# A change to a kernel

A Trainium2 kernel in raw Bass. Each change is traced through the code before it is run; then its result is given, and at the end why.

## The inputs

From the reference program:

~~~python
kernel_name = 'mk_vit_tower_d2_tok_img256_r4_3d72ec'
~~~

The reference program's inputs, by name, type and shape:

~~~text
x: float32 [64, 1, 64, 64]
L0_tok_W: float32 [64, 64]
L0_tok_b: float32 [64]
L0_attn_w_qkv: float32 [64, 192]
L0_attn_b_qkv: float32 [192]
L0_attn_w_proj: float32 [64, 64]
L0_attn_b_proj: float32 [64]
L0_attn_rel_pos_bias: float32 [8, 127]
L0_ffn_W_gat: float32 [64, 16]
L0_ffn_att_src: float32 [4, 4]
L0_ffn_att_dst: float32 [4, 4]
L0_ffn_b_gat: float32 [16]
L0_ffn_ln_gamma: float32 [16]
L0_ffn_ln_beta: float32 [16]
L0_ffn_W1: float32 [4, 64, 128]
L0_ffn_b1: float32 [4, 128]
L0_ffn_W2: float32 [4, 128, 64]
L0_ffn_b2: float32 [4, 64]
L0_ffn_edge_index: int32 [2, 262144]
L1_attn_Wq: float32 [64, 64]
L1_attn_bq: float32 [64]
L1_attn_Wk: float32 [64, 64]
L1_attn_bk: float32 [64]
L1_attn_Wv: float32 [64, 64]
L1_attn_bv: float32 [64]
L1_attn_Wl: float32 [64, 64]
L1_attn_bl: float32 [64]
L1_attn_gamma: float32 [64]
L1_attn_beta: float32 [64]
L1_ffn_gamma: float32 [64]
L1_ffn_beta: float32 [64]
L1_ffn_Wr: float32 [64, 8]
L1_ffn_br: float32 [8]
L1_ffn_W1: float32 [8, 64, 128]
L1_ffn_b1: float32 [8, 128]
L1_ffn_W2: float32 [8, 128, 64]
L1_ffn_b2: float32 [8, 64]
~~~

## The kernel

This version passes the check below. Parts that the changes do not touch are left out, as marked.

~~~python
from contextlib import ExitStack
import concourse.bass as bass
from concourse import mybir
F32 = mybir.dt.float32
BF16 = mybir.dt.bfloat16
I32 = mybir.dt.int32
ALU = mybir.AluOpType
ACT = mybir.ActivationFunctionType
AX = mybir.AxisListType
P = 128
D = 64
IMG = 64
WIN = 64
M = IMG * WIN
TILES = M // P
# ... lines 16 to 18 left out
E0, E1 = 4, 8
HID = 128
EDGES = 262144
EC = EDGES // P
# ... lines 23 to 25 left out
GCH = 8
CCH = 16
# ... lines 28 to 32 left out
NV = GH * (GE + 1)
# ... lines 34 to 39 left out
def bc(ap, n):
    return ap.unsqueeze(len(ap.shape)).broadcast_to([*ap.shape, n])
# ... lines 42 to 44 left out
class Memory:
    def __init__(self, nc, ctx):
        self.nc, self.ctx = nc, ctx
    def sb(self, name, shape, dt=F32):
        return self.ctx.enter_context(self.nc.sbuf_tensor(name, shape, dt))
    def ps(self, name, shape, dt=F32):
        return self.ctx.enter_context(self.nc.psum_tensor(name, shape, dt))
    def sem(self, name):
        return self.ctx.enter_context(self.nc.semaphore(name))
class Stage:
    def __init__(self, mem):
        self.nc, self.sem, self.ctx = mem.nc, mem.sem, ExitStack()
        m = Memory(mem.nc, self.ctx)
        self.sb, self.ps = m.sb, m.ps
# ... lines 59 to 62 left out
def allocate_constants(mem, a, k):
    k.ident = mem.sb("ident", [P, P])
# ... lines 65 to 69 left out
    k.att_src = mem.sb("att_src", [P, GH * GE])
    k.att_dst = mem.sb("att_dst", [P, GH * GE])
    k.b_gat = mem.sb("b_gat", [P, GH * GE])
    k.ln_gamma = mem.sb("ln_gamma", [P, GH * GE])
# ... lines 74 to 80 stand in the diff
    k.affine = mem.sb("moe1_affine", [D, 2])
    k.wr = mem.sb("moe1_wr", [D + 1, E1])
    k.eps = mem.sb("eps", [P, 1])
    k.headmask = mem.sb("headmask", [P, 2, NH])
    k.iota_lo = mem.sb("iota_lo", [P, P])
    k.lower = mem.sb("lower", [P, E1, E1])
    k.lower0 = mem.sb("lower0", [P, E0, E0])
    k.zero_mm = mem.sb("zero_mm", [P, 512])
# ... lines 89 to 92 left out
    loads = [
# ... lines 94 to 97 left out
        (k.bn[:, 1:2], a["L1_attn_beta"].rearrange("(p a) -> p a", a=1)),
        (k.affine[:, 0:1], a["L1_ffn_gamma"].rearrange("(p a) -> p a", a=1)),
        (k.affine[:, 1:2], a["L1_ffn_beta"].rearrange("(p a) -> p a", a=1)),
        (k.wr[0:D, :], a["L1_ffn_Wr"]), (k.wr[D:D + 1, :], row(a["L1_ffn_br"])),
# ... lines 102 to 107 stand in the diff
    for n, e in ((0, E0), (1, E1)):
        loads += [
            (k.w1[n][0:D], a[f"L{n}_ffn_W1"].rearrange("e d h -> d e h")),
            (k.w1[n][D:D + 1], a[f"L{n}_ffn_b1"].rearrange("(a e) h -> a e h", a=1)),
            (k.w2[n][:], a[f"L{n}_ffn_W2"].rearrange("e h d -> h e d")),
        ]
    for n, (w, b) in enumerate((("Wq", "bq"), ("Wk", "bk"), ("Wv", "bv"), ("Wl", "bl"))):
        loads += [(k.wl1[0:D, n, :], a[f"L1_attn_{w}"]), (k.wl1[D:D + 1, n, :], row(a[f"L1_attn_{b}"]))]
    return loads
def tokenize(nc, mem, a, k, h, xT_all, sort, loads):
    rows = a["x"].rearrange("b c (i p) w -> (b c i) (p w)", p=8)
# ... lines 119 to 121 left out
    xT = [mem.sb(f"patchT{b}", [D + 1, 1024]) for b in range(2)]
    pT = [mem.ps(f"patchT_ps{b}", [D, 8, P]) for b in range(2)]
    ph = [mem.ps(f"token_ps{b}", [P, 8, D]) for b in range(2)]
    weight_rows, weight_ps = mem.sb("wtok_rows", [D, D]), mem.ps("wtok_ps", [D, D])
    bias_rows, bias_ps = mem.sb("bias_rows", [WIN, NH, WIN]), mem.ps("bias_ps", [P, NH, WIN])
    reverse = mem.sb("reverse", [WIN, 2, WIN])
# ... lines 128 to 135 stand in the diff
        mem.sem(f"patch_{x}") for x in ("cut", "turned", "copied", "mapped", "saved"))
    with nc.Block() as block:
        @block.sync
        def _(sp):
            sp.dma_start(xrow[0][:], rows[0:P, :]).then_inc(loaded[0], 16)
            sp.dma_start(weight_rows[:], a["L0_tok_W"]).then_inc(weight_loaded, 16)
            sp.dma_start(k.wtok[D:D + 1, :], a["L0_tok_b"].rearrange("(a n) -> a n", a=1)).then_inc(weight_loaded, 16)
            sort.load(sp, a["L0_ffn_edge_index"])
            for c in range(1, n):
                sp.dma_start(xrow[c][:], rows[c * P:(c + 1) * P, :]).then_inc(loaded[c], 16)
            sp.dma_start(bias_rows[:], bass.AP(a["L0_attn_rel_pos_bias"].tensor, 0,
# ... lines 147 to 160 stand in the diff
            pool.affine_select(k.ident[:], k.ident[:], [[-1, P]], ALU.not_equal, 1.0, base=0,
                               channel_multiplier=1).then_inc(selected, 1)
            pool.affine_select(reverse[:], reverse[:], [[0, 2], [1, WIN]], ALU.not_equal, 1.0,
                               base=1 - WIN, channel_multiplier=1).then_inc(selected, 1)
            pool.affine_select(k.headmask[:], k.headmask[:], [[-D, 2], [-HD, NH]], ALU.is_ge, 0.0,
                               base=0, channel_multiplier=1).then_inc(selected, 1)
            for t, e in ((k.lower, E1), (k.lower0, E0)):
                pool.affine_select(t[:], t[:], [[1, e], [-1, e]], ALU.is_gt, 0.0, base=0,
                                   channel_multiplier=0).then_inc(selected, 1)
            pool.iota(k.iota_lo[:], [[1, P]], base=0, channel_multiplier=0,
                      allow_small_or_imprecise_dtypes=True).then_inc(selected, 1)
# ... lines 172 to 177 stand in the diff
            pe.wait_ge(weight_loaded, 32)
            pe.transpose(weight_ps[:], weight_rows[:], k.ident[0:D, 0:D]).then_inc(weight_turned, 1)
            for c in range(n):
# ... lines 181 to 184 left out
                for j in range(8):
                    ins = pe.transpose(pT[b][:, j, :], patch[b][:, j, :], k.ident[:])
# ... lines 187 to 190 left out
                elif c == 0:
                    pe.wait_ge(ones, 2)
# ... lines 193 to 197 left out
            pe.wait_ge(selected, 2)
# ... lines 199 to 201 left out
        def _(act):
            for c in range(n):
                act.wait_ge(turned, c + 1)
                if c > 1:
                    act.wait_ge(mapped, c - 1)
                act.activation(xT[c % 2][0:D, :].rearrange("k (s j) -> k s j", j=8),
                               pT[c % 2][:].rearrange("k j s -> k s j"), ACT.Copy).then_inc(copied, 1)
            act.wait_ge(bias_turned, 1)
            act.activation(k.relbias[:], bias_ps[:], ACT.Copy)
        @block.vector
        def _(dve):
            def take(c):
                dve.wait_ge(loaded[c], 16)
                if c > 1:
                    dve.wait_ge(turned, c - 1)
                dve.tensor_copy(patch[c % 2][:].rearrange("s j (p q) -> s j p q", p=8),
                                xrow[c][:].rearrange("s (p j q) -> s j p q", p=8, j=8)).then_inc(cut, 1)
            def save(c):
                dve.wait_ge(mapped, c + 1)
# ... lines 221 to 227 stand in the diff
            take(1)
            sort.form_keys(dve)
            for c in range(n):
                save(c)
# ... lines 232 to 239 stand in the diff
    s, xc, sq, xs, pT, pj = k.ln_s, xn, k.big, k.ln_xs, k.ln_pT, k.ln_pj
    step, centered, squared, summed, rooted, inverted, scaled, turned, evacuated, mapped, saved = k.ln_sems
    N = weight.shape[-1] if weight is not None else 0
    G, n = TILES // 8, TILES // 4
    steps, groups, chunks, projected = call * 2 * G, call * G, call * n, projections * n
    with nc.Block() as block:
        @block.vector
        def _(dve):
            def center(g):
                part = slice(8 * g, 8 * g + 8)
                dve.tensor_reduce(s[:, 0, part], h[:, part, :], AX.X, ALU.add).then_inc(step, 1)
                dve.wait_ge(step, steps + 2 * g + 1)
                dve.tensor_scalar(s[:, 1, part], s[:, 0, part], 1.0 / D, None, ALU.mult).then_inc(step, 1)
# ... lines 253 to 255 left out
            def square_sum(g):
                part = slice(8 * g, 8 * g + 8)
                dve.wait_ge(squared, groups + g + 1)
                dve.tensor_reduce(s[:, 2, part], sq[:, part, :], AX.X, ALU.add).then_inc(summed, 1)
            def invert(g):
                part = slice(8 * g, 8 * g + 8)
                dve.wait_ge(rooted, groups + g + 1)
                dve.reciprocal(s[:, 4, part], s[:, 3, part]).then_inc(inverted, 1)
# ... lines 264 to 277 left out
        def _(pool):
            for c in range(n):
                pool.wait_ge(inverted, groups + c // 2 + 1)
                if c > 1:
                    pool.wait_ge(turned, chunks + c - 1)
                part = slice(4 * c, 4 * c + 4)
                pool.tensor_tensor(xs[c % 2][:], xc[:, part, :], bc(s[:, 4, part], D), ALU.mult)\
                    .then_inc(scaled, 1)
        @block.scalar
        def _(act):
# ... lines 288 to 295 left out
            for g in range(G + 3):
                if g < G:
                    part = slice(8 * g, 8 * g + 8)
                    act.wait_ge(centered, groups + g + 1)
                    act.activation(sq[:, part, :], xc[:, part, :], ACT.Square).then_inc(squared, 1)
                if 0 < g <= G:
                    part = slice(8 * g - 8, 8 * g)
                    act.wait_ge(summed, groups + g)
# ... lines 304 to 329 left out
def window_attention(nc, mem, k, xT, h, sort):
# ... lines 331 to 350 left out
     proj_done, added, zeroed, ones) = (mem.sem("wa_" + x) for x in names)
    n = TILES
    OW = 2 * (HD + 1)
    with nc.Block() as block:
        @block.gpsimd
        def _(pool):
            def take(c, b, first):
                if not first:
                    pool.wait_ge(qkv_done, c - 1)
                pair = xT[:, bass.ts(c, P)].rearrange("d (r s) -> d r s", r=2)
                pool.tensor_copy(xs[b][:], bc_at(pair, 2, 2)).then_inc(x_ready, 1)
# ... lines 362 to 462 left out
        def _(act):
# ... lines 464 to 483 left out
            def turned(c, b, first):
# ... lines 485 to 487 left out
                act.activation(prT[b][:], t_ps[b][:], ACT.Copy).then_inc(probsT_ready, 1)
            def outT(c, b):
                act.wait_ge(o_turned, c + 1)
                act.activation(oT[b][0:D, :], o_ps[b][0:D, 128:256], ACT.Copy).then_inc(oT_ready, 1)
# ... lines 492 to 514 left out
        def _(dve):
# ... lines 516 to 525 left out
            def scale(c, b, first):
# ... lines 527 to 532 left out
                dve.tensor_tensor(o[b][:].rearrange("q (h d) -> q h d", d=HD), out[:, :, 0:HD],
                                  bc(rs[b][:], HD), ALU.mult).then_inc(o_scaled, 1)
            def add(c, b):
                dve.wait_ge(proj_done, c + 1)
                dve.tensor_tensor(h[:, bass.ds(c, 1), :].rearrange("p a d -> p (a d)"),
                                  h[:, bass.ds(c, 1), :].rearrange("p a d -> p (a d)"),
                                  o_ps[b][:, 256:256 + D], ALU.add).then_inc(added, 1)
# ... lines 540 to 542 left out
            for b in range(2):
                for x in range(2):
                    dve.memset(vbd[b][x * WIN:(x + 1) * WIN, :, :, x, HD:HD + 1], 1.0).then_inc(ones, 1)
                dve.memset(oT[b][D:D + 1, :], 1.0).then_inc(ones, 1)
            for b in range(2):
                bias(b, b, True)
            for c in range(n):
                b = c % 2
                sort.merge(dve, MERGES_TOKENS + (len(sort.network) - MERGES_TOKENS) * (c + 1) // n)
                scale(c, b, c < 2)
                if c > 0:
                    add(c - 1, 1 - b)
                if c + 2 < n:
                    bias(c + 2, b, False)
            add(n - 1, 1)
# ... lines 558 to 564 stand in the diff
        self.stat, self.top = mem.sb("edge_stat", [P, 4]), mem.sb("edge_top", [P, 4])
        self.lim = mem.sb("edge_limits", [P, 4], I32)
        self.limits = mem.sb("column_limits", [P, 3], I32)
        self.loaded, self.step = mem.sem("edges_loaded"), mem.sem("sort_step")
        self.counted, self.reduced = mem.sem("classes_counted"), mem.sem("classes_reduced")
        self.network = []
        run = 2
        while run <= EC:
# ... lines 573 to 576 left out
    def load(self, sp, edges):
        edges = edges.rearrange("a (p c) -> a p c", p=P)
        sp.dma_start(self.src[:], edges[0]).then_inc(self.loaded, 16)
        sp.dma_start(self.dst[:], edges[1]).then_inc(self.loaded, 16)
# ... lines 581 to 584 left out
    def form_keys(self, dve):
        A, B, src, dst = self.keys[:], self.other[:], self.src, self.dst
# ... lines 587 to 611 left out
    def find_digits(self, dve):
        A, C = self.keys[:], self.other[:]
        assert self.merges == len(self.network) and self.merges % 2 == 0, "the sorted keys are in their place"
        key, src, dst, lo, hi, stat = self.hi, self.src, self.dst, self.lo, self.hi, self.stat
        dve.wait_ge(self.step, self.done)
        self.after(dve, dve.tensor_scalar(C, A, CLASS_LAST, 0.0, ALU.is_lt, ALU.add, accum_out=stat[:, 0:1]))
        self.after(dve, dve.tensor_scalar(C, A, CLASS_NONE, 0.0, ALU.is_lt, ALU.add, accum_out=stat[:, 1:2]))
        dve.tensor_scalar(stat[:, 2:3], stat[:, 0:1], -1.0, None, ALU.mult).then_inc(self.counted, 1)
# ... lines 620 to 633 left out
            def _(pool):
                pool.wait_ge(self.counted, 1)
                pool.partition_all_reduce(top[:, 0:3], self.stat[:, 0:3], P, bass.bass_isa.ReduceOp.max)\
                    .then_inc(self.reduced, 1)
            @block.vector
            def _(dve):
                def after(ins):
                    self.after(dve, ins)
                dve.wait_ge(self.reduced, 1)
                after(dve.tensor_scalar(lim[:, 0:1], top[:, 0:1], -1.0, None, ALU.add))
                after(dve.tensor_scalar(lim[:, 1:2], top[:, 1:2], float(2 * CCH - 1), None, ALU.add))
                after(dve.tensor_scalar(lim[:, 2:3], top[:, 2:3], -1.0, float(EC - 1), ALU.mult, ALU.min))
                sh = (2 * GCH).bit_length() - 1
                after(dve.tensor_scalar(lim[:, 0:1], lim[:, 0:1], sh, None, ALU.arith_shift_right))
                sh = (2 * CCH).bit_length() - 1
                after(dve.tensor_scalar(lim[:, 1:3], lim[:, 1:3], sh, None, ALU.arith_shift_right))
                after(dve.tensor_scalar(limits[:, 0:1], lim[:, 0:1], float(EXPERT_PAIRS), None, ALU.max))
                after(dve.tensor_scalar(lim[:, 2:3], lim[:, 2:3],
                                        float(EC // (2 * CCH) - COUNT_PAIRS - 1), None, ALU.min))
                after(dve.tensor_tensor(lim[:, 3:4], lim[:, 1:2], lim[:, 2:3], ALU.subtract))
                after(dve.tensor_scalar(limits[:, 1:2], lim[:, 3:4],
                                        float(COUNT_PAIRS + 1), None, ALU.max))
                after(dve.tensor_copy(limits[:, 2:3], lim[:, 2:3]))
def graph_router(nc, mem, a, k, hg, sort, xT, ys, gates):
    W = GH * GE
    srow, drow = mem.sb("src_rows", [P, TILES, NSRC]), mem.sb("dst_rows", [P, TILES, NDST])
# ... lines 660 to 669 left out
        mem.sem(x) for x in ("src_rows_ready", "dst_rows_ready", "src_max_ready", "src_top_ready"))
    src_stored, last_loaded, dst_stored = mem.sem("src_rows_stored"), mem.sem("last_row_loaded"), mem.sem("dst_rows_stored")
    self_shift, last_shift, self_exp, last_exp = (
        mem.sem(x) for x in ("self_shifted", "last_shifted", "self_exp", "last_exp"))
# ... lines 674 to 677 left out
        def _(dve):
            done = 0
            def after(ins):
                nonlocal done
                ins.then_inc(step, 1)
                done += 1
                dve.wait_ge(step, done)
            after(dve.tensor_tensor(prod[:], hg[:], bc_at(k.att_src[:], 1, TILES), ALU.mult))
            dve.tensor_copy(srow[:, :, 0:W], hg[:]).then_inc(src_ready, 1)
            dve.tensor_reduce(sview, prod[:].rearrange("p t (h e) -> p t h e", e=GE), AX.X,
                              ALU.add).then_inc(src_ready, 1)
            dve.wait_ge(src_ready, 2)
            dve.tensor_reduce(mx[:], sview.rearrange("p t h -> p h t"), AX.X, ALU.max).then_inc(max_ready, 1)
            after(dve.tensor_tensor(prod[:], hg[:], bc_at(k.att_dst[:], 1, TILES), ALU.mult))
            after(dve.tensor_reduce(dview, prod[:].rearrange("p t (h e) -> p t h e", e=GE), AX.X, ALU.add))
            dve.wait_ge(top_ready, 1)
            after(dve.tensor_tensor(e[:, 0], dview, bc_at(top[:], 1, TILES), ALU.add))
            dve.scalar_tensor_tensor(mview, e[:, 0], 0.2, e[:, 0], ALU.mult, ALU.max).then_inc(dst_ready, 1)
            dve.wait_ge(dst_ready, 1)
        @block.gpsimd
        def _(pool):
            pool.wait_ge(max_ready, 1)
            pool.partition_all_reduce(top[:], mx[:], P, bass.bass_isa.ReduceOp.max).then_inc(top_ready, 1)
        @block.sync
        def _(sp):
            sp.wait_ge(src_ready, 2)
            sp.dma_start(srow_dram.rearrange("(t p) f -> p t f", p=P), srow[:]).then_inc(src_stored, 16)
            sp.wait_ge(src_stored, 16)
            sp.dma_start(last[:], bass.AP(srow_dram.tensor, (M - 1) * NSRC, [[0, P], [1, NSRC]]))\
              .then_inc(last_loaded, 16)
            sp.wait_ge(dst_ready, 1)
            sp.dma_start(drow_dram.rearrange("(t p) f -> p t f", p=P), drow[:]).then_inc(dst_stored, 16)
            sp.wait_ge(dst_stored, 16)
# ... lines 711 to 716 left out
    spread = [loop.sb(f"edge_spread{b}", [P, GCH, TILES, NV]) for b in range(2)]
    si, di = ([loop.sb(f"edge_{x}_index{b}", [P, GCH], I32) for b in range(2)] for x in ("src", "dst"))
    clo = [loop.sb(f"count_onehot_lo{b}", [P, CCH, P], BF16) for b in range(2)]
    chi = [loop.sb(f"count_onehot_hi{b}", [P, CCH, TILES], BF16) for b in range(2)]
    hs = [loop.sb(f"moe0_hidden{b}", [P, 512]) for b in range(2)]
# ... lines 722 to 725 left out
    acc = mem.ps("edge_acc", [P, 2, 512])
    HALF = TILES // 2 * NV
    count_acc = acc[:, 0, HALF:HALF + TILES]
    h_ps = [mem.ps(f"moe0_h_ps{b}", [P, 512]) for b in range(2)]
    y_ps = [mem.ps(f"moe0_y_ps{b}", [P, 512]) for b in range(2)]
    (index_ready, olo_ready, ohi_ready, added, leaky, shifted, exp_done, weighted, spread_ready, used,
     summed) = (mem.sem("edge_" + x) for x in (
         "index_ready", "olo_ready", "ohi_ready", "added", "leaky", "shifted", "exp_done", "weighted",
         "spread_ready", "used", "summed"))
    clo_ready, chi_ready, counted = (mem.sem("count_" + x) for x in ("lo_ready", "hi_ready", "used"))
    h_done, gelu_done, y_done, y_saved = (mem.sem("moe0_" + x) for x in ("h_done", "gelu_done", "y_done", "y_saved"))
    gathered = [mem.sem(f"edge_gathered{b}") for b in range(2)]
    PAIRS = EC // (2 * GCH)
    CPAIRS = EC // (2 * CCH)
    w1, w2 = k.w1[0], k.w2[0]
    with nc.Block() as block:
        @block.vector
        def _(dve):
# ... lines 744 to 749 left out
            def chunk(c, b, first, turn):
                dve.wait_ge(gathered[b], turn)
                dve.tensor_tensor(ee[b][:, 0], gs[b][:, :, W:NSRC], gd[b][:, :, 0:GH], ALU.add).then_inc(added, 1)
                dve.wait_ge(added, c + 1)
# ... lines 754 to 756 left out
                dve.tensor_tensor(ee[b][:, 0], ee[b][:, 1], gd[b][:, :, GH:NDST], ALU.subtract).then_inc(shifted, 1)
                dve.wait_ge(exp_done, c + 1)
                dve.tensor_tensor(val[b][:, :, :, 0:GE], gs[b][:, :, 0:W].rearrange("p c (h e) -> p c h e", e=GE),
                                  bc(val[b][:, :, :, GE], GE), ALU.mult).then_inc(weighted, 1)
# ... lines 761 to 764 left out
                dve.tensor_tensor(ohi[b][:], bc_at(iota[:, 0:TILES], 1, GCH),
                                  bc(sort.hi[:, bass.ts(c, GCH)], TILES), ALU.is_equal).then_inc(ohi_ready, 1)
                dve.wait_ge(weighted, c + 1)
                dve.wait_ge(ohi_ready, c + 1)
                dve.tensor_tensor(spread[b][:], bc_at(val[b][:].rearrange("p c h e -> p c (h e)"), 2, TILES),
                                  bc(ohi[b][:], NV), ALU.mult).then_inc(spread_ready, 1)
            def count(pair):
                column = nc.s_assert_within(at + pair, 0, CPAIRS - 1)
                for q in range(2):
                    c = 2 * pair + q
                    dve.wait_ge(counted, c + 1)
                    part = bass.ds(column * (2 * CCH) + q * CCH, CCH)
                    dve.tensor_tensor(clo[q][:], bc_at(iota_row, 1, CCH), bc(sort.last_lo[:, part], P),
                                      ALU.is_equal).then_inc(clo_ready, 1)
                    dve.tensor_tensor(chi[q][:], bc_at(iota[:, 0:TILES], 1, CCH),
                                      bc(sort.last_hi[:, part], TILES), ALU.is_equal).then_inc(chi_ready, 1)
            def save(i, e):
                dve.wait_ge(y_done, 4 * i + e + 1)
# ... lines 783 to 790 left out
            dve.tensor_tensor(e[:, 0], e[:, 1], mview, ALU.subtract).then_inc(self_shift, 1)
# ... lines 792 to 795 left out
            dve.tensor_tensor(e[:, 1], e[:, 2], mview, ALU.subtract).then_inc(last_shift, 1)
# ... lines 797 to 814 left out
            with dve.Fori(EXPERT_PAIRS, n + 1) as i:
                for b in range(2):
                    chunk(2 * i + b, b, False, 256 * i + 256)
            with dve.Fori(COUNT_PAIRS, m) as i:
                count(i)
        @block.gpsimd
        def _(pool):
# ... lines 822 to 829 stand in the diff
                    pool.indirect_dma_start(gs[b][:, j, :], None, srow_dram,
                                            bass.IndirectOffsetOnAxis(si[b][:, j:j + 1], axis=0))\
                        .then_inc(gathered[b], 16)
                    pool.indirect_dma_start(gd[b][:, j, :], None, drow_dram,
                                            bass.IndirectOffsetOnAxis(di[b][:, j:j + 1], axis=0))\
                        .then_inc(gathered[b], 16)
            pool.wait_ge(dst_stored, 16)
            n = pool.value_load(sort.limits[0:1, 0:1], min_val=EXPERT_PAIRS, max_val=PAIRS - 1)
            gather(0, 0, True)
            gather(1, 1, True)
            with pool.Fori(1, n + 1) as i:
                for b in range(2):
                    gather(2 * i + b, b, False)
        @block.scalar
        def _(act):
# ... lines 845 to 872 stand in the diff
                pe.wait_ge(olo_ready, c + 1)
                pe.wait_ge(spread_ready, c + 1)
                for j in range(GCH):
                    rows = spread[b][:, j].rearrange("p t v -> p (t v)")
                    for half in range(2):
                        ins = pe.matmul(acc[:, half, 0:HALF], olo[b][:, j, :],
                                        rows[:, half * HALF:(half + 1) * HALF], start=False, stop=False,
# ... lines 880 to 889 left out
            def experts(i, two, first):
                for x in two:
                    if not first:
                        pe.wait_ge(gelu_done, 4 * i + x - 1)
                    pe.matmul(h_ps[x % 2][:], w1[:, x, :], xT[:, bass.ts(i, 512)]).then_inc(h_done, 1)
                for x in two:
                    pe.wait_ge(gelu_done, 4 * i + x + 1)
                    if not first:
                        pe.wait_ge(y_saved, 4 * i + x - 1)
                    for t in range(4):
                        ins = pe.matmul(y_ps[x % 2][:, t * D:(t + 1) * D], hs[x % 2][:, t * P:(t + 1) * P],
                                        w2[:, x, :])
                    ins.then_inc(y_done, 1)
            n = pe.value_load(sort.limits[0:1, 0:1], min_val=EXPERT_PAIRS, max_val=PAIRS - 1)
            m = pe.value_load(sort.limits[0:1, 1:2], min_val=COUNT_PAIRS + 1, max_val=CPAIRS)
            pe.sem_inc(counted, 2)
# ... lines 906 to 925 left out
            ins.then_inc(summed, 1)
# ... lines 927 to 931 left out
    centered, squared, var_ready, std_ready = (
        mem.sem(f"agg_{x}") for x in ("centered", "squared", "var_ready", "std_ready"))
    fstep = mem.sem("agg_step")
    with nc.Block() as block:
        @block.vector
        def _(dve):
# ... lines 938 to 947 left out
            for half in range(2):
                part = own[:, half * 16:(half + 1) * 16].rearrange("p t h e -> p (t h e)")
# ... lines 950 to 957 left out
            dve.tensor_tensor(nrm[:], agg[:], bc(st[:, 1], W), ALU.subtract).then_inc(centered, 1)
# ... lines 959 to 968 left out
        def _(act):
            act.wait_ge(centered, 1)
            act.activation(sq[:], nrm[:], ACT.Square).then_inc(squared, 1)
            act.wait_ge(var_ready, 1)
            act.activation(st[:, 3], st[:, 2], ACT.Sqrt, bias=k.eps[:, 0:1], scale=1.0 / W).then_inc(std_ready, 1)
    choose(nc, mem, k.lower0, E0, scores, gates, "moe0")
def choose(nc, mem, lower, E, scores, gates, name):
# ... lines 976 to 978 left out
    step, shifted, exp_done = (mem.sem(f"{name}_choose_{x}") for x in ("step", "shifted", "exp_done"))
    with nc.Block() as block:
        @block.vector
        def _(dve):
# ... lines 983 to 989 left out
            dve.tensor_tensor(z[:], scores[:], bc(s[:, 0], E), ALU.subtract).then_inc(shifted, 1)
# ... lines 991 to 1004 left out
        def _(act):
            act.wait_ge(shifted, 1)
            act.activation(z[:], z[:], ACT.Exp).then_inc(exp_done, 1)
def combine(nc, mem, ys, gates, h):
    parts = {"vector": slice(0, 20), "gpsimd": slice(20, TILES)}
    added, scaled = ({e: mem.sem(f"combine_{e}_{x}") for e in parts} for x in ("added", "scaled"))
    def total(eng, name):
        part = parts[name]
        for e in range(E0):
            y = ys[e][:, part, :]
            eng.tensor_tensor(y, y, bc(gates[:, part, e], D), ALU.mult).then_inc(scaled[name], 1)
        for e in range(E0):
            eng.wait_ge(scaled[name], e + 1)
            if e:
                eng.wait_ge(added[name], e)
            eng.tensor_tensor(h[:, part, :], h[:, part, :], ys[e][:, part, :], ALU.add).then_inc(added[name], 1)
    with nc.Block() as block:
        @block.vector
        def _(dve):
            total(dve, "vector")
# ... lines 1025 to 1114 stand in the diff
    v = [mem.sb(f"ia_v{b}", [WIN, 8, D]) for b in range(2)]
    sc = [mem.sb(f"ia_scores{b}", [P, 4, WIN]) for b in range(2)]
    ex = [mem.sb(f"ia_exp{b}", [P, 4, WIN]) for b in range(2)]
    pr = [mem.sb(f"ia_probs{b}", [P, 4, WIN]) for b in range(2)]
# ... lines 1119 to 1121 left out
    qk_ps = [mem.ps(f"ia_qk_ps{b}", [P, 512]) for b in range(2)]
    v_ps = [mem.ps(f"ia_v_ps{b}", [D, 512]) for b in range(2)]
# ... lines 1124 to 1128 left out
    (x_ready, qk_done, v_done, qk_ready, v_ready, scores_done, max_done, shifted, exp_done, sum_done, rsum_done,
     probs_done, turned, probsT_ready, o_done, oT_ready, y_done, y_saved, counted, ones) = (
         mem.sem("ia_" + x) for x in names)
# ... lines 1132 to 1142 left out
    with nc.Block() as block:
        @block.gpsimd
        def _(pool):
            def take(c, b, first):
                if not first:
                    pool.wait_ge(v_done, c - 1)
                pool.tensor_copy(xs[b][:].rearrange("d a r s -> d (a r s)"), xT[:, bass.ts(c, 512)])\
                    .then_inc(x_ready, 1)
            def normal(c, b, first):
# ... lines 1152 to 1154 left out
                pool.tensor_tensor(pr[b][:], ex[b][:], bc(rs[b][:], WIN), ALU.mult).then_inc(probs_done, 1)
# ... lines 1156 to 1165 left out
        def _(pe):
            def queries(c, b, first):
# ... lines 1168 to 1170 left out
                pe.sem_inc(k.pe_passed, 1)
# ... lines 1172 to 1176 left out
            def values_in(c, b, first):
                if not first:
                    pe.wait_ge(counted, c - 1)
                    pe.sem_inc(k.pe_passed, 1)
# ... lines 1181 to 1183 left out
            def scores(c, b, first):
# ... lines 1185 to 1187 left out
                pe.sem_inc(k.pe_passed, 1)
# ... lines 1189 to 1230 left out
        def _(act):
# ... lines 1232 to 1252 left out
            def output(c, b, first):
                act.wait_ge(o_done, c + 1)
                if not first:
                    act.wait_ge(y_done, c - 1)
                act.activation(oT[b][0:D, :], qk_ps[b][0:D, :], ACT.Copy).then_inc(oT_ready, 1)
# ... lines 1258 to 1298 left out
def batch_norm_add(nc, mem, k, xT, yT, stats, h):
# ... lines 1300 to 1304 left out
    step, var_ready, std_ready, scaled, relued, summed, turned, added = (
        mem.sem("bn_" + x) for x in ("step", "var_ready", "std_ready", "scaled", "relued", "summed", "turned", "added"))
    n = 8
    with nc.Block() as block:
        @block.vector
        def _(dve):
# ... lines 1311 to 1321 left out
            def total(c, b, first):
                dve.wait_ge(relued, c + 1)
                if not first:
                    dve.wait_ge(turned, c - 1)
                dve.tensor_tensor(s[b][:], r[b][:], xT[0:D, bass.ts(c, 512)], ALU.add).then_inc(summed, 1)
# ... lines 1327 to 1347 left out
        def _(act):
            act.wait_ge(var_ready, 1)
            act.activation(mv[:, 2:3], mv[:, 1:2], ACT.Sqrt, bias=k.eps[0:D, 0:1]).then_inc(std_ready, 1)
            def relu(c, b, first):
                act.wait_ge(scaled, c + 1)
                if not first:
                    act.wait_ge(summed, c - 1)
                act.activation(r[b][:], z[b][:], ACT.Relu, bias=k.bn[:, 1:2]).then_inc(relued, 1)
            twice(act, n, relu)
        @block.tensor
        def _(pe):
            def turn(c, b, first):
                pe.wait_ge(summed, c + 1)
                if not first:
                    pe.wait_ge(added, c - 1)
                pe.sem_inc(k.pe_passed, 1)
                for t in range(4):
                    ins = pe.transpose(t_ps[b][:, t, :], s[b][:, t * P:(t + 1) * P], k.ident[0:D, 0:D])
                ins.then_inc(turned, 1)
            twice(pe, n, turn)
class Names:
    pass
def program(nc, a, out):
    with ExitStack() as ctx:
        mem = Memory(nc, ctx)
# ... lines 1373 to 1375 left out
        xT = mem.sb("xT", [D + 1, M])
# ... lines 1377 to 1380 left out
        gates = [mem.sb("gates0", [P, TILES, E0]), mem.sb("gates1", [P, TILES, E1])]
        logits = mem.sb("logits1", [P, TILES, E1])
        k.pe_passed, k.pool_passed = mem.sem("tensor_waits_passed"), mem.sem("gpsimd_waits_passed")
        def stage():
            return Stage(mem)
        k.ln_sems = [mem.sem(f"ln_{x}") for x in (
# ... lines 1387 to 1396 left out
        sort = EdgeSort(mem)
        ys = [xn[:], k.big[:], *(t[:].rearrange("p (t d) -> p t d", d=D) for t in (sort.keys, sort.other))]
        loads = allocate_constants(mem, a, k)
# ... lines 1400 to 1411 left out
        with stage() as m:
            yT = m.sb("yT", [D, M])
            stats = m.sb("bn_stats", [D, 8 * 6])
            with stage() as m2:
                image_attention(nc, m2, k, xT, yT, stats)
            with stage() as m2:
                batch_norm_add(nc, m2, k, xT, yT, stats, h)
        norm("ln3", weight=k.wr[:], out=logits, affine=k.affine)
# ... lines 1420 to 1432 stand in the diff
        'L0_ffn_edge_index', 'L1_attn_Wq', 'L1_attn_bq', 'L1_attn_Wk', 'L1_attn_bk', 'L1_attn_Wv',
        'L1_attn_bv', 'L1_attn_Wl', 'L1_attn_bl', 'L1_attn_gamma', 'L1_attn_beta', 'L1_ffn_gamma',
        'L1_ffn_beta', 'L1_ffn_Wr', 'L1_ffn_br', 'L1_ffn_W1', 'L1_ffn_b1', 'L1_ffn_W2', 'L1_ffn_b2']
# ... lines 1436 to 1448 left out
~~~

## The check

Each version is built for the chip and then run in the instruction-level simulator with its race detector on. The run must end, and the outputs must be finite and agree with the reference within bounds. A version can fail by a data race, a semaphore race, a deadlock, NaN or inf, wrong values, a read of memory that it has not written, or a refusal by the build. The simulator fills memory that was never written with NaN and refuses most reads of bytes that still belong to an earlier tile. The race detector takes semaphore waits and drains, with what follows from them, as order. Queue order serves between TensorE's matmuls and transposes, except in the row-tile case below; on another engine it does not order a compute instruction's write after an earlier compute instruction's read, whatever the distance. It also counts as data races, when nothing orders them, two engines on one PSUM bank and 32-partition quadrant, reads included; two matmuls from different row tiles of one tiling mode into one bank and quadrant; and two Pool instructions in which different Q7 cores both read or both write the same 16 partitions, the cores being counted from each operand's start partition. A wait on an engine's compute instruction covers its earlier compute instructions. Most reads of SBUF or PSUM bytes last written under another tensor's name are refused, padding included.

## Change 1, to the kernel above

~~~diff
--- before.py
+++ after.py
@@ -74,7 +74,10 @@
     k.ln_beta = mem.sb("ln_beta", [P, GH * GE])
     k.w1 = [mem.sb("moe0_w1", [D + 1, E0, HID]), mem.sb("moe1_w1", [D + 1, E1, HID])]
     k.w2 = [mem.sb("moe0_w2", [HID, E0, D]), mem.sb("moe1_w2", [HID, E1, D])]
-    k.b2 = mem.sb("moe1_b2", [4 * E1, 4, D])
+    k.b2_cols = mem.sb("moe1_b2_cols", [P, E1 // 2])
+    k.pick = mem.sb("pick", [12 * E1, E1 // 2, 4, P], BF16)
+    k.pick_small = mem.sb("pick_small", [12 * E1, E1 // 2, 4, 2])
+    k.fold = mem.sb("fold", [P, D])
     k.b2_rows = mem.sb("moe0_b2_rows", [P, E0, D])
     k.wl1 = mem.sb("attn1_w", [D + 1, 4, D])
     k.bn = mem.sb("attn1_bn", [D, 2])
@@ -102,6 +105,8 @@
     ]
     for dst, name in ((k.att_src, "L0_ffn_att_src"), (k.att_dst, "L0_ffn_att_dst")):
         loads.append((dst[:], everywhere(a[name], GH * GE)))
+    for p in range(E1 // 2):
+        loads.append((k.b2_cols[:, p:p + 1], a["L1_ffn_b2"][2 * p:2 * p + 2, :].rearrange("r (d a) -> (r d) a", a=1)))
     loads.append((k.b2_rows[:].rearrange("p e d -> p (e d)"), everywhere(a["L0_ffn_b2"], E0 * D)))
     for dst, name in ((k.b_gat, "L0_ffn_b_gat"), (k.ln_gamma, "L0_ffn_ln_gamma"), (k.ln_beta, "L0_ffn_ln_beta")):
         loads.append((dst[:], everywhere(a[name], GH * GE)))
@@ -128,8 +133,8 @@
     loaded = [mem.sem(f"images_loaded{c}") for c in range(n)]
     weight_loaded, bias_loaded, constants_loaded = (
         mem.sem(f"{x}_loaded") for x in ("wtok", "window_bias", "constants"))
-    filled, selected, masked, b2_zeroed, ones = (
-        mem.sem(x) for x in ("constants_filled", "constants_selected", "headmask_made", "b2_zeroed", "patch_ones"))
+    filled, selected, masked, picked, ones = (
+        mem.sem(x) for x in ("constants_filled", "constants_selected", "headmask_made", "pick_made", "patch_ones"))
     weight_turned, weight_ready, bias_turned = (
         mem.sem(x) for x in ("wtok_turned", "wtok_ready", "window_bias_turned"))
     cut, turned, copied, mapped, saved = (
@@ -147,14 +152,11 @@
                                                [[1, WIN], [2 * WIN - 1, NH], [1, WIN]])).then_inc(bias_loaded, 16)
             for dst, src in loads:
                 sp.dma_start(dst, src).then_inc(constants_loaded, 16)
-            sp.wait_ge(b2_zeroed, 1)
-            for t in range(4):
-                sp.dma_start(k.b2[t * E1:(t + 1) * E1, t, :], a["L1_ffn_b2"]).then_inc(constants_loaded, 16)
-            sp.wait_ge(constants_loaded, 16 * (len(loads) + 4))
+            sp.wait_ge(constants_loaded, 16 * len(loads))
         @block.gpsimd
         def _(pool):
             fills = ((k.ident, 0.0), (reverse, 0.0), (k.eps, EPS), (k.headmask, 1.0), (k.lower, 1.0),
-                     (k.lower0, 1.0), (k.zero_mm, 0.0))
+                     (k.lower0, 1.0), (k.zero_mm, 0.0), (k.pick_small, 0.0))
             for t, v in fills:
                 pool.memset(t[:], v).then_inc(filled, 1)
             pool.wait_ge(filled, len(fills))
@@ -172,6 +174,10 @@
             pool.wait_ge(selected, 3)
             pool.affine_select(k.headmask[:], k.headmask[:], [[D, 2], [HD, NH]], ALU.is_ge, 0.0,
                                base=HD - 1, channel_multiplier=-1).then_inc(masked, 1)
+            for j in range(3):
+                pool.affine_select(k.pick_small[:], k.pick_small[:], [[-2, E1 // 2], [-3 * E1, 4], [-1, 2]],
+                                   ALU.not_equal, 1.0, base=-j * E1, channel_multiplier=1).then_inc(picked, 1)
+                pool.wait_ge(picked, j + 1)
         @block.tensor
         def _(pe):
             pe.wait_ge(selected, 1)
@@ -221,7 +227,6 @@
                 dve.tensor_copy(h[:, 8 * c:8 * c + 8, :], ph[c % 2][:]).then_inc(saved, 1)
             for b in range(2):
                 dve.memset(xT[b][D:D + 1, :], 1.0).then_inc(ones, 1)
-            dve.memset(k.b2[:], 0.0).then_inc(b2_zeroed, 1)
             take(0)
             dve.wait_ge(weight_turned, 1)
             dve.tensor_copy(k.wtok[0:D, :], weight_ps[:]).then_inc(weight_ready, 1)
@@ -232,8 +237,14 @@
                 if c + 2 < n:
                     take(c + 2)
                 sort.merge(dve, MERGES_TOKENS * (c + 1) // n)
+            for rows in (sort.src_rows, sort.dst_rows):
+                dve.memset(rows[:, EC:EC + 2 * GCH], 0)
             dve.memset(xT_all[D:D + 1, :], 1.0)
             dve.memset(k.wgat[D:D + 1, :], 0.0)
+            dve.tensor_tensor(k.fold[:], k.ident[:, 0:D], k.ident[:, D:P], ALU.add)
+            dve.wait_ge(picked, 3)
+            dve.tensor_copy(k.pick[:].rearrange("r p t (x m) -> r (p t x) m", x=2),
+                            bc(k.pick_small[:].rearrange("r p t x -> r (p t x)"), D))
             dve.wait_ge(masked, 1)
             dve.tensor_tensor(k.headmask[:, 0, :], k.headmask[:, 0, :], k.headmask[:, 1, :], ALU.add)
 def normalize(nc, mem, k, h, xn, xT, call, projections, weight=None, out=None, affine=None):
@@ -558,7 +569,8 @@
             sort.find_digits(dve)
 class EdgeSort:
     def __init__(self, mem):
-        self.src, self.dst = mem.sb("edge_src", [P, EC], I32), mem.sb("edge_dst", [P, EC], I32)
+        self.src_rows, self.dst_rows = (mem.sb(f"edge_{x}", [P, EC + 2 * GCH], I32) for x in ("src", "dst"))
+        self.src, self.dst = self.src_rows[:, 0:EC], self.dst_rows[:, 0:EC]
         self.keys, self.other = mem.sb("edge_keys", [P, EC]), mem.sb("sort_other", [P, EC])
         self.lo, self.hi = mem.sb("edge_dst_lo", [P, EC], I32), mem.sb("edge_dst_hi", [P, EC], I32)
         self.last_lo, self.last_hi = mem.sb("last_dst_lo", [P, EC], BF16), mem.sb("last_dst_hi", [P, EC], BF16)
@@ -822,8 +834,6 @@
             def gather(c, b, first):
                 if not first:
                     pool.wait_ge(weighted, c - 1)
-                pool.tensor_copy(si[b][:], sort.src[:, bass.ts(c, GCH)]).then_inc(index_ready, 1)
-                pool.tensor_copy(di[b][:], sort.dst[:, bass.ts(c, GCH)]).then_inc(index_ready, 1)
                 pool.wait_ge(index_ready, 2 * c + 2)
                 pool.sem_inc(k.pool_passed, 1)
                 for j in range(GCH):
@@ -845,28 +855,38 @@
             def exps(c, b):
                 act.wait_ge(shifted, c + 1)
                 act.activation(val[b][:, :, :, GE], ee[b][:, 0], ACT.Exp).then_inc(exp_done, 1)
+            def indices(c, b, first):
+                if not first:
+                    act.wait_ge(weighted, c - 1)
+                act.activation(si[b][:], sort.src_rows[:, bass.ts(c, GCH)], ACT.Copy).then_inc(index_ready, 1)
+                act.activation(di[b][:], sort.dst_rows[:, bass.ts(c, GCH)], ACT.Copy).then_inc(index_ready, 1)
             def gelu(i, e, first):
                 act.wait_ge(h_done, 4 * i + e + 1)
                 if not first:
                     act.wait_ge(y_done, 4 * i + e - 1)
                 act.activation(hs[e % 2][:], h_ps[e % 2][:], ACT.Gelu).then_inc(gelu_done, 1)
             n = act.value_load(sort.limits[0:1, 0:1], min_val=EXPERT_PAIRS, max_val=PAIRS - 1)
+            for b in range(2):
+                indices(b, b, True)
             act.wait_ge(self_shift, 1)
             act.activation(own[:, :, :, GE], e[:, 0], ACT.Exp).then_inc(self_exp, 1)
             act.wait_ge(last_shift, 1)
             act.activation(from_last[:, :, :, GE], e[:, 1], ACT.Exp).then_inc(last_exp, 1)
             for b in range(2):
                 exps(b, b)
+                indices(b + 2, b, False)
                 for x in range(2 * b, 2 * b + 2):
                     gelu(0, x, x < 2)
             with act.Fori(1, EXPERT_PAIRS) as i:
                 for b in range(2):
                     exps(2 * i + b, b)
+                    indices(2 * i + b + 2, b, False)
                     for x in range(2 * b, 2 * b + 2):
                         gelu(i, x, False)
             with act.Fori(EXPERT_PAIRS, n + 1) as i:
                 for b in range(2):
                     exps(2 * i + b, b)
+                    indices(2 * i + b + 2, b, False)
         @block.tensor
         def _(pe):
             def sums(c, b):
@@ -1025,90 +1045,153 @@
         @block.gpsimd
         def _(pool):
             total(pool, "gpsimd")
-def experts(nc, mem, k, layer, E, xT, gates, h):
-    w1, w2, b2 = k.w1[layer], k.w2[layer], k.b2
-    nm = f"moe{layer}_"
-    g = mem.sb(nm + "g", [P, 4, E])
-    gT = mem.sb(nm + "gT", [4 * E, P])
-    hs = [mem.sb(f"{nm}hidden{b}", [P, 512]) for b in range(2)]
-    tmp = [mem.sb(f"{nm}weighted{b}", [P, 4, D]) for b in range(2)]
-    acc = mem.sb(nm + "acc", [P, 4, D])
-    h_ps = [mem.ps(f"{nm}h_ps{b}", [P, 512]) for b in range(2)]
-    y_ps = [mem.ps(f"{nm}y_ps{b}", [P, 4, D]) for b in range(2)]
-    g_ps = mem.ps(nm + "g_ps", [4 * E, P])
-    b_ps = mem.ps(nm + "b_ps", [P, 4, D])
-    (g_ready, g_turned, gT_ready, b_done, acc_ready, h_done, gelu_done, y_done, weighted, added) = (
-        mem.sem(nm + x) for x in ("g_ready", "g_turned", "gT_ready", "b_done", "acc_ready", "h_done", "gelu_done",
-                                  "y_done", "weighted", "added"))
+def experts(nc, mem, k, xT, gates, h, out):
+    w1, w2, E, PAIRS = k.w1[1], k.w2[1], E1, E1 // 2
+    R = 3 * E
+    rest = mem.sb("gate_rest", [P, TILES, E])
+    part = [mem.sb(f"gate_part{j}", [P, TILES, E], BF16) for j in range(3)]
+    parts = mem.sb("gate_parts", [P, TILES, 3, E])
+    g, gT = mem.sb("moe1_g", [P, 4, R]), mem.sb("moe1_gT", [4 * R, P], BF16)
+    hs = [mem.sb(f"moe1_hidden{b}", [P, 512]) for b in range(4)]
+    tmp = [mem.sb(f"moe1_weighted{b}", [P, 512]) for b in range(2)]
+    acc = mem.sb("moe1_acc", [P, 512])
+    h_ps = [mem.ps(f"moe1_h_ps{b}", [P, 512]) for b in range(2)]
+    y_ps = [mem.ps(f"moe1_y_ps{b}", [P, 512]) for b in range(2)]
+    G = [mem.sb(f"moe1_G{b}", [P, 512]) for b in range(2)]
+    G_ps = [mem.ps(f"moe1_G_ps{b}", [P, 512]) for b in range(2)]
+    g_ps, f_ps = mem.ps("moe1_g_ps", [4 * R, P]), mem.ps("moe1_fold_ps", [P, 4, D])
+    (split, g_ready, g_turned, gT_ready, spread, G_ready, h_done, gelu_done, y_done, weighted, added, folded, summed) = (
+        mem.sem("moe1_" + x) for x in ("split", "g_ready", "g_turned", "gT_ready", "spread", "G_ready", "h_done", "gelu_done",
+                                       "y_done", "weighted", "added", "folded", "summed"))
+    stored = mem.sem("output_stored")
     n = TILES // 4
     with nc.Block() as block:
         @block.tensor
         def _(pe):
+            def hidden(c, e):
+                pe.wait_ge(gelu_done, c * E + e + 1)
+                pe.matmul(h_ps[e % 2][:], w1[:, e, :], xT[:, bass.ts(c, 512)]).then_inc(h_done, 1)
+            def output(c, p):
+                u = c * PAIRS + p
+                pe.wait_ge(gelu_done, 2 * u + 4)
+                pe.wait_ge(weighted, u + 1)
+                for r in range(2):
+                    e = (2 * p + r) % E
+                    ins = pe.matmul(y_ps[p % 2][r * D:(r + 1) * D, :], w2[:, e, :], hs[e % 4][:])
+                ins.then_inc(y_done, 1)
+            def gates_of(c, p):
+                pe.wait_ge(gT_ready, c + 1)
+                pe.wait_ge(G_ready, c * PAIRS + p + 1)
+                for t in range(4):
+                    ins = pe.matmul(G_ps[p % 2][:, t * P:(t + 1) * P], k.pick[:, p, t, :], gT[:])
+                ins.then_inc(spread, 1)
+            def fold(c):
+                pe.wait_ge(added, c * PAIRS + 2)
+                pe.wait_ge(summed, c)
+                for t in range(4):
+                    ins = pe.matmul(f_ps[:, t, :], acc[:, t * P:(t + 1) * P], k.fold[:])
+                ins.then_inc(folded, 1)
+            def chunk(c, first):
+                for p in range(PAIRS):
+                    hidden(c, 2 * p)
+                    if p or not first:
+                        output(c, p - 1)
+                    if p == 0:
+                        pe.wait_ge(g_ready, c + 1)
+                        pe.transpose(g_ps[:], g[:].rearrange("p t e -> p (t e)"), k.ident[:]).then_inc(g_turned, 1)
+                    hidden(c, 2 * p + 1)
+                    gates_of(c, p)
+                    if p == 1 and not first:
+                        fold(c)
             pe.sem_inc(y_done, 2)
-            with pe.Fori(0, n) as c:
-                u = c * E
-                def hidden(e):
-                    pe.wait_ge(gelu_done, u + e + 1)
-                    ins = pe.matmul(h_ps[e % 2][:], w1[:, e, :], xT[:, bass.ts(c, 512)])
-                    ins.then_inc(h_done, 1)
-                def output(e):
-                    pe.wait_ge(gelu_done, u + e + 3)
-                    pe.wait_ge(weighted, u + e + 1)
-                    for t in range(4):
-                        ins = pe.matmul(y_ps[e % 2][:, t, :], hs[e % 2][:, t * P:(t + 1) * P], w2[:, e, :])
-                    ins.then_inc(y_done, 1)
-                hidden(0)
-                pe.wait_ge(g_ready, c + 1)
-                pe.sem_inc(k.pe_passed, 1)
-                pe.transpose(g_ps[:], g[:].rearrange("p t e -> p (t e)"), k.ident[:]).then_inc(g_turned, 1)
-                hidden(1)
-                pe.wait_ge(gT_ready, c + 1)
-                pe.wait_ge(acc_ready, c)
-                pe.sem_inc(k.pe_passed, 1)
-                pe.matmul(b_ps[:].rearrange("p t d -> p (t d)"), gT[:], b2[:].rearrange("g t d -> g (t d)"))\
-                  .then_inc(b_done, 1)
-                output(0)
-                for e in range(2, E):
-                    hidden(e)
-                    output(e - 1)
-                output(E - 1)
+            chunk(0, True)
+            with pe.Fori(1, n) as c:
+                chunk(c, False)
+            output(n, -1)
+            fold(n)
         @block.scalar
         def _(act):
-            act.sem_inc(gelu_done, 2)
-            with act.Fori(0, n) as c:
+            def chunk(c):
                 for e in range(E):
                     act.wait_ge(h_done, c * E + e + 1)
-                    act.wait_ge(y_done, c * E + e + 1)
-                    act.activation(hs[e % 2][:], h_ps[e % 2][:], ACT.Gelu).then_inc(gelu_done, 1)
+                    act.wait_ge(y_done, c * PAIRS + e // 2 + 1)
+                    act.activation(hs[e % 4][:], h_ps[e % 2][:], ACT.Gelu).then_inc(gelu_done, 1)
                     if e == 0:
                         act.wait_ge(g_turned, c + 1)
-                        act.wait_ge(b_done, c)
                         act.activation(gT[:], g_ps[:], ACT.Copy).then_inc(gT_ready, 1)
+                    if e % 2:
+                        act.wait_ge(spread, c * PAIRS + e // 2 + 1)
+                        act.wait_ge(weighted, c * PAIRS + e // 2 + 1)
+                        act.activation(G[e // 2 % 2][:], G_ps[e // 2 % 2][:], ACT.Copy).then_inc(G_ready, 1)
+            act.sem_inc(gelu_done, 2)
+            act.sem_inc(G_ready, 2)
+            with act.Fori(0, n) as c:
+                chunk(c)
         @block.vector
         def _(dve):
+            def weigh(c, p):
+                u = c * PAIRS + p
+                dve.wait_ge(y_done, u + 3)
+                dve.wait_ge(G_ready, u + 3)
+                dve.wait_ge(added, u + 1)
+                dve.scalar_tensor_tensor(tmp[p % 2][:], y_ps[p % 2][:], k.b2_cols[:, p % PAIRS:p % PAIRS + 1],
+                                         G[p % 2][:], ALU.add, ALU.mult).then_inc(weighted, 1)
+            def total(c):
+                dve.wait_ge(folded, c)
+                tiles = h[:, bass.ds(c * 4 - 4, 4), :]
+                dve.tensor_tensor(tiles, tiles, f_ps[:], ALU.add).then_inc(summed, 1)
+            def take(c):
+                dve.tensor_copy(g[:], parts[:, bass.ts(c, 4), :, :].rearrange("p t j e -> p t (j e)"))\
+                   .then_inc(g_ready, 1)
             dve.sem_inc(weighted, 2)
-            with dve.Fori(0, n) as c:
+            dve.sem_inc(summed, 1)
+            source = gates[:]
+            for j in range(3):
+                dve.tensor_copy(part[j][:], source).then_inc(split, 1)
+                dve.wait_ge(split, 3 * j + 1)
+                dve.tensor_copy(parts[:, :, j, :], part[j][:]).then_inc(split, 1)
+                if j < 2:
+                    dve.tensor_tensor(rest[:], source, part[j][:], ALU.subtract).then_inc(split, 1)
+                    source = rest[:]
+                dve.wait_ge(split, min(3 * j + 3, 8))
+            take(0)
+            for p in range(PAIRS - 1):
+                weigh(0, p)
+            with dve.Fori(1, n) as c:
                 dve.wait_ge(g_turned, c)
-                dve.wait_ge(weighted, c * E + 2)
-                dve.tensor_copy(g[:], gates[:, bass.ts(c, 4), :]).then_inc(g_ready, 1)
-                dve.wait_ge(added, c * E + 2)
-                dve.wait_ge(b_done, c + 1)
-                dve.tensor_tensor(acc[:], b_ps[:], h[:, bass.ts(c, 4), :], ALU.add).then_inc(acc_ready, 1)
-                for e in range(E):
-                    dve.wait_ge(y_done, c * E + e + 3)
-                    dve.wait_ge(added, c * E + e + 1)
-                    dve.tensor_tensor(tmp[e % 2][:], y_ps[e % 2][:], bc(g[:, :, e], D), ALU.mult)\
-                       .then_inc(weighted, 1)
+                take(c)
+                weigh(c, -1)
+                weigh(c, 0)
+                total(c)
+                weigh(c, 1)
+                weigh(c, 2)
+            weigh(n, -1)
+            total(n)
         @block.gpsimd
         def _(pool):
+            def chunk(c, first):
+                for p in range(PAIRS):
+                    pool.wait_ge(weighted, c * PAIRS + p + 3)
+                    if p == 0:
+                        if not first:
+                            pool.wait_ge(folded, c)
+                        pool.sem_inc(k.pool_passed, 1)
+                        pool.tensor_copy(acc[:], tmp[0][:]).then_inc(added, 1)
+                    else:
+                        pool.wait_ge(added, c * PAIRS + p + 2)
+                        pool.tensor_tensor(acc[:], acc[:], tmp[p % 2][:], ALU.add).then_inc(added, 1)
             pool.sem_inc(added, 2)
-            with pool.Fori(0, n) as c:
-                pool.wait_ge(acc_ready, c + 1)
-                for e in range(E):
-                    pool.wait_ge(weighted, c * E + e + 3)
-                    pool.wait_ge(added, c * E + e + 2)
-                    out = acc[:] if e < E - 1 else h[:, bass.ts(c, 4), :]
-                    pool.tensor_tensor(out, acc[:], tmp[e % 2][:], ALU.add).then_inc(added, 1)
+            chunk(0, True)
+            with pool.Fori(1, n) as c:
+                chunk(c, False)
+        @block.sync
+        def _(sp):
+            tokens = out.rearrange("(t r) s d -> (r s) t d", r=2)
+            for i in range(4):
+                sp.wait_ge(summed, (i + 1) * n // 4 + 1)
+                tiles = slice(i * TILES // 4, (i + 1) * TILES // 4)
+                sp.dma_start(tokens[:, tiles, :], h[:, tiles, :]).then_inc(stored, 16)
+            sp.wait_ge(stored, 64)
 def image_attention(nc, mem, k, xT, yT, stats):
     xs = [mem.sb(f"ia_x{b}", [D + 1, 4, 2, WIN]) for b in range(2)]
     qk = [mem.sb(f"ia_qk{b}", [P, 2, 4, WIN]) for b in range(2)]
@@ -1420,13 +1503,7 @@
         with stage() as m:
             choose(nc, m, k.lower, E1, logits, gates[1], "moe1")
         with stage() as m:
-            experts(nc, m, k, 1, E1, xT, gates[1], h)
-        stored = mem.sem("output_stored")
-        with nc.Block() as block:
-            @block.sync
-            def _(sp):
-                sp.dma_start(out.rearrange("(t r) s d -> (r s) t d", r=2), h[:]).then_inc(stored, 16)
-                sp.wait_ge(stored, 16)
+            experts(nc, m, k, xT, gates[1], h, out)
 _INS = ['x', 'L0_tok_W', 'L0_tok_b', 'L0_attn_w_qkv', 'L0_attn_b_qkv', 'L0_attn_w_proj', 'L0_attn_b_proj',
         'L0_attn_rel_pos_bias', 'L0_ffn_W_gat', 'L0_ffn_att_src', 'L0_ffn_att_dst', 'L0_ffn_b_gat',
         'L0_ffn_ln_gamma', 'L0_ffn_ln_beta', 'L0_ffn_W1', 'L0_ffn_b1', 'L0_ffn_W2', 'L0_ffn_b2',
~~~

### Trace

**Step 1, the diff in order.**
- Constants: `k.b2` goes; `b2_cols` [P,4], `pick` [96,4,4,128] bf16, `pick_small` [96,4,4,2] and `fold` [P,64] arrive.
- Loads: four column loads for `b2_cols`; the sync engine drops four b2 DMAs and the `b2_zeroed` wait.
- Pool: one more fill and three selects on `picked`. DVE: edge padding memsets, `fold`, `pick`.
- `EdgeSort`: `src_rows`/`dst_rows` are [P, EC+16]; `src` and `dst` are views.
- Router: index copies move from Pool to ScalarE.
- `experts` is rewritten: eight PSUM tensors, 13 semaphores, output store inside the block.

**Step 2, `pick`.** With E1 = 8, the select value is p - 2a - 24t - x - 8j, so 1.0 goes where p = 24t + 8j + 2a + x. Each pass waits `picked >= j + 1`, and the fill is covered by `filled >= len(fills)`. DVE waits `picked >= 3` before expanding x into 64 columns. The merged dim (p t x) has strides 512, 128, 64, so it merges to 32 x 64, as does the source. Row order t, j, e matches `g` seen as "p (t e)" with 24 per t.

**Step 3, `fold`.** Does DVE read `k.ident` without waiting for Pool? It waited on `weight_turned`, and that transpose follows `pe.wait_ge(selected, 1)`. The order is transitive. `fold[q, d]` is 1 where q mod 64 = d.

**Step 4, constant loads.** Rows 2p and 2p+1 of b2 flatten to 128 values in column p. The final wait is 16 * len(loads), equal to the increments left. The removed `b2_zeroed` wait guarded only the deleted tensor.

**Step 5, router indices.** EC = 2048, PAIRS = 128. For i = n = 127 the last call is c = 2*127+1+2 = 257, columns 2056 to 2063, inside 2064. Columns 2048 to 2063 are memset under the same tensor name, in an earlier block. The edge DMAs write columns 0 to 2047 only.

**Step 6, index reuse.** Could ScalarE overwrite `si[b]` while chunk c-2's gather reads it? `act.wait_ge(weighted, c - 1)` means chunk c-2 is weighted, and that chunk began with `dve.wait_ge(gathered[b], turn)`, 16 DMAs of 16 = 256. Pool waits `index_ready >= 2*c + 2`, raised now only by ScalarE in order. Values below 2^24 survive the fp32 copy.

**Step 7, does the new ScalarE wait block?** After `exps(0)` it waits for `weighted` 1; DVE needs only `exp_done` 1 between its shift and its weighting. At the end i = n asks for 2n+1 and 2n+2, and DVE makes 2n+2. It closes. DVE lines 744 to 749 and 797 to 814 are left out and not judged.

**Step 8, PSUM.** `h_ps`, `y_ps`, `G_ps` take six banks; `g_ps` (512 B) and `f_ps` (1 KiB) remain. Might these two be packed into one bank, putting ScalarE and PE together? The old `y_ps` pair was 1 KiB each, with PE writing one while DVE read the other; packed, that passing version would have collided. Hence each tensor has its own bank, eight in all.

**Step 9, gate split.** j=0: counts 1, 2, 3, wait 3. j=1: 4, 5, 6, wait 6. j=2: 7, 8, wait min(9,8) = 8. Each read follows a wait on its producer. Parts are bf16-valued, so the bf16 `gT` loses nothing.

**Step 10, slots of pair u = 4c+p.**
- `output` waits `gelu_done >= 2u+4`: 2 + 2(u+1), exact. For p = -1, experts 6 and 7, `hs` 2 and 3, `y_ps[1]`: consistent with u odd.
- `weighted >= u+1` means pair u-2 is weighted, freeing `y_ps` and, on ScalarE, `G`.
- gelu waits `y_done >= u+1`: output u-2 done, so `hs` slots are free.
- `gates_of` waits `G_ready >= u+1`: G_ps of u-2 is copied.
- `weigh` waits u+3 on `y_done` and `G_ready`, its own pair, and `added >= u+1`, freeing `tmp`. It has one PSUM tensor input.

**Step 11, once-per-chunk buffers.** `gT` is rewritten after ScalarE waited `spread >= 4c+4`, covering its last reader. `g_ps` is rewritten after `gT_ready`. `g` is rewritten after `dve.wait_ge(g_turned, c)`. Pool's first copy into `acc` waits `folded >= c`; `fold(c)` itself waits `added >= 4c+2`, all of chunk c-1. `f_ps` is guarded by `summed >= c`, starting at 1.

**Step 12, progress.** In chunk 0, hidden 0, transpose, hidden 1 and gates 0 need only starting credit plus gelu 0 and `gT`. Pair 3's output comes in chunk 1 and needs `weighted` 4, from weigh(0,1). The second transpose needs take(1), after weigh(0,2), whose `y_done` 5 comes from output(0,2) earlier on PE. fold(1) needs `added` 6, so `weighted` 6 from weigh(1,-1), with `y_done` 6 already issued. weigh(1,0) needs output(1,0), before the fold, and `G_ready` 7 from spread 5. total(1) then gets `folded` 1. A middle chunk repeats this with every `weighted`, `y_done`, `added`, `G_ready` and `spread` target up four. At the end, output(8,-1) has u = 31, gelu 66 = 2+64; fold(8) needs 34 = 2+32.

**Step 13, arithmetic and store.** `y_ps` holds (expert half, d) by token; adding b2 and multiplying by G matches partition for partition. Two M=64 outputs start at partitions 0 and 64. `fold` returns token by d, and `total` adds to tiles 4c-4 to 4c-1. Stores wait `summed` 3, 5, 7, 9; starting at 1, two totals finish each eight tiles. `stored` reaches 64.

**Step 14, space.** Permanent growth: 4096+128+256+16+128-1024, about 3.6 KB per partition; the whole total cannot be formed. The expert stage itself is about 25 KB. PE loses its `pe_passed` increments here; the old `output` had none before matmuls reading freshly written `hs`, so the data waits stand alone.

**Step 15, forecast.** No fault follows from the printed lines. The riskiest access is ScalarE writing `si[b]`/`di[b]` under an in-flight gather, closed by `act.wait_ge(weighted, c - 1)`. Residual risk lies in SBUF space and unseen lines using `sort.src`. The version is expected to pass.

Verdict before the run: it passes the check (chance of passing: 85 in 100).

### Result

The version passed the check.

## Why change 1 passed

A near version failed with a data race:

~~~text
RaceCondition: Single-core race (core 0)
READ(gate_parts) without proper synchronization with prior op WRITE(gate_parts) which is DVE instruction #830, but this READ is only synchronized with DVE instructions through #829.
Prior Instruction I-4616 : DVE TensorCopy wait:S[moe1_split]>=5 out=[dt.float32@gate_parts_set+16:[[768, 128], [24, 32], [1, 8]]] in=[dt.bfloat16@gate_part2_set:[[256, 128], [1, 256]]] 
Current Instruction I-4617 : DVE TensorCopy out=[dt.float32@moe1_g_set:[[96, 128], [1, 96]]] in=[dt.float32@gate_parts_set:[[768, 128], [1, 96]]]  update:S[moe1_g_ready]++1
~~~

From that version to this one:

~~~diff
--- before.py
+++ after.py
@@ -1149,10 +1149,10 @@
             for j in range(3):
                 dve.tensor_copy(part[j][:], source).then_inc(split, 1)
-                dve.wait_ge(split, 2 * j + 1)
-                dve.tensor_copy(parts[:, :, j, :], part[j][:])
+                dve.wait_ge(split, 3 * j + 1)
+                dve.tensor_copy(parts[:, :, j, :], part[j][:]).then_inc(split, 1)
                 if j < 2:
                     dve.tensor_tensor(rest[:], source, part[j][:], ALU.subtract).then_inc(split, 1)
-                    dve.wait_ge(split, 2 * j + 2)
                     source = rest[:]
+                dve.wait_ge(split, min(3 * j + 3, 8))
             take(0)
             for p in range(PAIRS - 1):
@@ -1176,4 +1176,5 @@
                         if not first:
                             pool.wait_ge(folded, c)
+                        pool.sem_inc(k.pool_passed, 1)
                         pool.tensor_copy(acc[:], tmp[0][:]).then_inc(added, 1)
                     else:
~~~

The easiest place to break is the hand-off from the gate split to `take(0)`, both on VectorE. The last write of `parts` is `dve.tensor_copy(parts[:, :, j, :], part[j][:]).then_inc(split, 1)` at j = 2, and `take(0)` reads `parts` straight after it.

The eight increments run 1, 2, 3; 4, 5, 6; 7, 8. `dve.wait_ge(split, min(3 * j + 3, 8))` therefore ends on 8, which only that last copy can supply.

In the near version the copy into `parts` carried no increment. Its j = 2 wait was 2 * 2 + 1 = 5, which covers nothing later than the write of `part[2]`. The message shows this: I-4616, with `wait:S[moe1_split]>=5`, writes `gate_parts`, and I-4617 reads it while synchronized only through DVE #829, not #830.

The deciding rule is in the message: a read needs synchronization with the prior write, even on one engine. The Trainium skill's VectorE page agrees that the DRAIN does not make a same-engine read-after-write safe, and reports a stale tail of the tile measured on trn2. The effect of this exact pair on a chip was not run.

The trace in hindsight. The forecast was right. Step 9 decided it: it recounted the split as 1, 2, 3; 4, 5, 6; 7, 8 with waits 3, 6 and 8. The near version had counterparts of the first two, `2 * j + 2` after each subtraction, and lacked only the last. It did not name `take(0)` as the read at risk, and step 15 ranked the `si[b]`/`di[b]` rewrite as riskier.

Step 1 is false in "13 semaphores": the list names 13, and `stored` makes 14 in `experts`. Step 12's "only" in chunk 0 leaves out `g_ready` 1, for which the first transpose waits and which `take(0)` supplies.

Step 8 rested on an inference about bank placement from the passing kernel, step 14 on a space total that could not be formed, and step 7 left unprinted VectorE lines unjudged. The pass settles for the checker the doubts over space, bank sharing and unseen uses of `sort.src`.

To carry over: when a VectorE chain gains a copy whose result the next VectorE instruction reads with no drain between, check that the last write itself increments a semaphore and that the wait before the read reaches that count; a wait satisfied by an earlier instruction does not cover it.
